# A change to a kernel

A Trainium2 kernel in raw Bass. Each change is traced through the code before it is run; then its result is given, and at the end why.

## The inputs

From the reference program:

~~~python
kernel_name = 'mk_vit_tower_d1_tok_img768_r4_afa6cb'
~~~

The reference program's inputs, by name, type and shape:

~~~text
x: float32 [8, 3, 128, 128]
L0_tok_ln_gamma: float32 [3840]
L0_tok_ln_beta: float32 [3840]
L0_tok_w: float32 [3840, 192]
L0_tok_b: float32 [192]
L0_attn_qkv_w: float32 [576, 192]
L0_attn_qkv_b: float32 [576]
L0_attn_out_w: float32 [192, 192]
L0_attn_out_b: float32 [192]
L0_ffn_router_w: float32 [8, 192]
L0_ffn_w1: float32 [8, 192, 768]
L0_ffn_b1: float32 [8, 768]
L0_ffn_w2: float32 [8, 768, 192]
L0_ffn_b2: float32 [8, 192]
~~~

## The kernel

This version passes the check below. Parts that the changes do not touch are left out, as marked.

~~~python
from contextlib import ExitStack
import concourse.bass as bass
from concourse import mybir
F32 = mybir.dt.float32
F32R = mybir.dt.float32r
U32 = mybir.dt.uint32
ALU = mybir.AluOpType
ACT = mybir.ActivationFunctionType
AX_X = mybir.AxisListType.X
P = 128
PATCH = 16
LN_EPS = 1e-5
HEADS = 12
STRIDE = 8
NEG = -1e30
def vit_tower(nc, x, tok_gamma, tok_beta, tok_w, tok_b, qkv_w, qkv_b, out_w, out_b,
              router_w, w1, b1, w2, b2, out):
    B, C, IMG, _ = x.shape
    D = tok_w.shape[1]
    E, _, F = w1.shape
    GRID = IMG // PATCH
    S = GRID * GRID
    T = B * S
    TT = T // P
    HD = D // HEADS
    NK = S // STRIDE
    SHIFTS = 5
    FEAT = SHIFTS * C * PATCH * PATCH
    QR = PATCH // 2
    REM = D - P
    FC = F // P
    SPAN = 3 * D + D + E
    OUT0, ROUT0 = 3 * D, 4 * D
    WROWS = 96
    HALO = 112
    NX = 8
    LMH = 2 * D + 2
    HIGH0 = D + 2
    STAGE = 2 * F + FC * D
    assert (D, HD, S, T, E, F) == (192, 16, 64, 512, 8, 768)
    with ExitStack() as ctx:
        def sb(name, shape, dt=F32):
            return ctx.enter_context(nc.sbuf_tensor(name, shape, dt))
        def sem(name):
            return ctx.enter_context(nc.semaphore(name))
        ps = ctx.enter_context(nc.psum_tensor("ps", [P, 8, 512], F32))
# ... lines 47 to 67 left out
        early = sb("early", [P, C * QR * IMG + 2 * GRID * HALO])
# ... lines 69 to 73 left out
        shifted = sb("shifted", [P, SHIFTS * 2 * C * D])
# ... lines 75 to 96 left out
        qkvb_row = sb("qkvb_row", [P, 3 * D])
# ... lines 98 to 105 left out
        raw = sb("raw", [P, 9 * 2 * P])
# ... lines 107 to 116 left out
        rs = sb("rs", [P, 2, TT])
        norm = sb("norm", [P, TT * 2 * P])
        n1 = n2 = norm[:, :].rearrange("p (t n) -> p t n", t=TT)
        tiles = [a.rearrange("p (w q x) -> p w q x", w=GRID, q=QR)
                 for a in (stage0[:, 0:TT * 2 * P], stage0[:, TT * 2 * P:2 * TT * 2 * P], norm[:, :])]
        nt = sb("nt", [P, 4, T], F32R)
        kv = shifted[:, 0:TT * 4 * D].rearrange("p (t s n) -> p t s n", t=TT, s=2)
        vbd = shifted[:, TT * 4 * D:TT * 4 * D + B * D].rearrange("p (b n) -> p b n", b=B)
        qtok = shifted[:, TT * 4 * D + B * D:TT * 4 * D + B * D + TT * D].rearrange("p (t n) -> p t n", t=TT)
        G, TG = 2, 2 * P
        kb = early[:, STAGE:STAGE + 8 * D].rearrange("p (t s n) -> p t s n", t=TT, s=2)
        qb = raw[:, 4 * D:8 * D].rearrange("p (t n) -> p t n", t=TT)
        prod = halo[:, 0:4 * D].rearrange("p (r s n) -> p r s n", r=2, s=2)
        part_sum = [a.rearrange("p (r t n) -> p r t n", r=2, t=2) for a in (halo[:, 4 * D:8 * D], raw[:, 8 * D:12 * D])]
        ptsb = halo[0:WROWS, 3 * T:4 * T]
        qt = sq[:, 0, :, :]
        kts = sq[:, 1, 0, 0:2 * S].rearrange("p (k n) -> p k n", k=2)
        kbd_a = sq[:, 1, 1, :].rearrange("p (b g j) -> p b g j", b=B, g=8)
        kbd_b = sq[:, 2, 0, 0:B * 4 * NK].rearrange("p (b g j) -> p b g j", b=B, g=4)
        NS = NK + 2
        sc = sb("sc", [P, TT, NS, HEADS])
# ... lines 138 to 148 left out
        NG = 4
# ... lines 150 to 176 left out
        s_bn, s_mv, s_ve, s_rs, s_n = (sem(n) for n in ("s_bn", "s_mv", "s_ve", "s_rs", "s_n"))
        s_hb, s_vssb = sem("s_hb"), sem("s_vssb")
        s_tile = [sem(f"s_tile{c}") for c in range(C)]
        s_nt, s_nhi, s_nlo = sem("s_nt"), sem("s_nhi"), sem("s_nlo")
        s_qt, s_qtsb, s_kbd = sem("s_qt"), sem("s_qtsb"), sem("s_kbd")
        s_vps, s_vbd = sem("s_vps"), sem("s_vbd")
        s_tok, s_kvsb = sem("s_tok"), sem("s_kvsb")
        s_kb, s_prod, s_near, s_sps, s_sc, s_mx, s_sub, s_exp = (
            sem(n) for n in ("s_kb", "s_prod", "s_near", "s_sps", "s_sc", "s_mx", "s_sub", "s_exp"))
        s_rden, s_ptps, s_pt, s_pv, s_pvn, s_o = (
            sem(n) for n in ("s_rden", "s_ptps", "s_pt", "s_pv", "s_pvn", "s_o"))
        s_ao = sem("s_ao")
        s_at, s_ahi, s_alo, s_op, s_h2 = (sem(n) for n in ("s_at", "s_ahi", "s_alo", "s_op", "s_h2"))
        s_n2t, s_n2hi, s_n2lo = sem("s_n2t"), sem("s_n2hi"), sem("s_n2lo")
        s_rt, s_gmax, s_gsub, s_gexp, s_gtop, s_gidx, s_goh, s_gden, s_gate = (
# ... lines 192 to 206 left out
        XB = [1, 2, 3, 4, 5, 6]
        HB = [1, 2, 3, 4]
        WB = [5, 6, 5, 6]
        EMB0, SQB, UB, BETAB = 1, 7, 0, 7
        BETA0 = 300
        SQ0 = 256
        NTB, QB, KB, VB, SB = (5, 6), 7, 6, (6, 0, 1, 2), 7
        PTB, PVB, ATB, OB, N2B = (6, 2), (0, 1), (3, 4), (5, 6), (7, 4)
        RB = 5
        EARLY = 2
        LAG = 3
        HPB = [0, 1, 2, 3]
        GTB = HPB[(2 * FC - LAG - 1) % 4]
        AB = [4, 5, 6, 7]
        WGROUPS = [(0, 0, 4, 0), (1, 0, 4, 0), (0, 4, 4, 384), (1, 4, 4, 384)]
        XGROUPS = 2 * C
        def gather_halo(eng, k):
            px = img.rearrange("p c q (w x) -> p w c q x", x=PATCH)
            g = nc.vector
            q_edge = QR - 1 if k == 0 else 0
            g.tensor_copy(halo_g[:, k, 1:GRID, 0:3 * QR].rearrange("p w (c q) -> p w c q", c=C),
                          px[:, 0:GRID - 1, :, :, PATCH - 1]).then_inc(s_gather, 1)
            g.tensor_copy(halo_g[:, k, 0:GRID - 1, 3 * QR:6 * QR].rearrange("p w (c q) -> p w c q", c=C),
                          px[:, 1:GRID, :, :, 0]).then_inc(s_gather, 1)
            g.tensor_copy(halo_g[:, k, :, 64:HALO].rearrange("p w (c x) -> p w c x", c=C),
                          px[:, :, :, q_edge, :]).then_inc(s_gather, 1)
        GATHERS = 3
        def retile(copy_op, c):
            copy_op(tiles[c], img[:, c].rearrange("p q (w x) -> p w q x", x=PATCH)).then_inc(s_tile[c], 1)
        def split_low(pool, e, slot):
# ... lines 237 to 242 left out
            nc.gpsimd.tensor_tensor(ws[REM:P, W1R:W1R + F], st[REM:P, F:2 * F],
                                    ws[REM:P, W1R:W1R + F].bitcast(F32), ALU.subtract).then_inc(s_w1lo, 1)
            pool.wait_ge(s_w1lo, e + 1)
            pool.wait_ge(s_w2hi, e * 2 + 2)
            w2v = ws[:, W2S:].rearrange("p (c n) -> p c n", c=FC)
            nc.gpsimd.tensor_tensor(w2v[:, :, 0:D], st[:, 2 * F:].rearrange("p (c n) -> p c n", c=FC),
                                    w2v[:, :, D:].bitcast(F32), ALU.subtract).then_inc(s_w2lo, 1)
        def copy(o, a):
            return nc.scalar.activation(o, a, ACT.Copy)
        def split_high(slot, part):
            st, ws = staged[slot], wsplit[slot]
            if part < 2:
                to = (W1H, W1R)[part]
                copy(ws[:, to:to + F], st[:, part * F:(part + 1) * F]).then_inc(s_w1hi, 1)
            else:
                c = slice((part - 2) * FC // 2, (part - 1) * FC // 2)
                copy(ws[:, W2S:].rearrange("p (c n) -> p c n", c=FC)[:, c, D:],
                     st[:, 2 * F:].rearrange("p (c n) -> p c n", c=FC)[:, c]).then_inc(s_w2hi, 1)
        def small_dmas(sp):
            def every(ap):
                return ap.unsqueeze(0).broadcast_to([P, ap.shape[0]])
# ... lines 264 to 267 left out
            sp.dma_start(tokb_row[:], every(tok_b)).then_inc(d_rows, 16)
            sp.dma_start(qkvb_row[:], every(qkv_b)).then_inc(d_rows, 16)
            sp.dma_start(outb_row[:], every(out_b)).then_inc(d_rows, 16)
            for n, (o, m) in enumerate(((0, P), (P, REM), (D, P), (D + P, REM))):
                sp.dma_start(bqk[0:m, n:n + 1], qkv_b[o:o + m].unsqueeze(1),
                             allow_slow_non_contiguous=True).then_inc(d_bqk, 16)
            sp.dma_start(b2sb[:], b2).then_inc(d_bqk, 16)
        SMALL_DMAS, BQK_DMAS = 4, 5
        def triple(dst, x_of, w_of, x_stationary):
            order = ((0, 0), (0, 1), (1, 0), (2, 2), (3, 2)) if x_stationary else \
                ((0, 0), (1, 0), (0, 1), (2, 2), (3, 2))
            for n, (a, b) in enumerate(order):
                lhs, rhs = (x_of(a), w_of(b)) if x_stationary else (w_of(b), x_of(a))
                mm = nc.tensor.matmul(dst, lhs, rhs, start=(n == 0), stop=(n == 4))
            return mm
        HALO_W_DMAS = 3 * C
        def load_expert(sp, e, slot):
            st = staged[slot]
            w1e, w2e = w1[bass.ds(e, 1)], w2[bass.ds(e, 1)]
            sp.dma_start(st[:, 0:F], w1e[:, 0:P, :].rearrange("o p f -> (o p) f")).then_inc(d_stage[slot], 16)
            for half in range(2):
                sp.dma_start(st[half * REM:half * REM + REM, F:2 * F],
                             w1e[:, P:D, :].rearrange("o p f -> (o p) f")).then_inc(d_stage[slot], 16)
            sp.dma_start(st[:, 2 * F:].rearrange("p (c n) -> p c n", c=FC),
                         w2e.rearrange("o (c p) n -> (o p) c n", p=P)).then_inc(d_stage[slot], 16)
        STAGE_DMAS = 4
        @block.sync
        def _(sp):
# ... lines 296 to 299 left out
            OFF = [0, 1, -1, PATCH, -PATCH]
# ... lines 301 to 316 left out
            small_dmas(sp)
            sp.wait_ge(s_xt, XGROUPS)
            load_expert(sp, 0, 0)
            sp.wait_ge(s_ht, 4)
            load_expert(sp, 1, 1)
            for t in range(TT):
                sp.wait_ge(s_kvsb, 2 * t + 1)
                if t == 0:
                    sp.wait_ge(s_first, 1)
                sp.dma_start(kv[1:P, t, 1], kv[0:P - 1, t, 0]).then_inc(d_prev[t], 16)
                if t > 0:
                    sp.dma_start(kv[0:1, t, 1], kv[P - 1:P, t - 1, 0]).then_inc(d_prev[t], 16)
            with sp.Fori(1, E // 2) as i:
                for slot in range(2):
# ... lines 331 to 339 left out
        def _(pool):
            nc.gpsimd.memset(gb_nat[:, :, 2, :], 1.0).then_inc(c_ones, 1)
            step = [0]
            def then(ins):
                step[0] += 1
                ins.then_inc(c_pool, 1)
                pool.wait_ge(c_pool, step[0])
# ... lines 347 to 413 left out
            pool.wait_ge(s_merge, 2 * C * SHIFTS)
            nc.gpsimd.memset(kv[0:1, 0, 1], 0.0).then_inc(s_first, 1)
            def rstd(which, g):
                pool.wait_ge(s_ve, which * G + g + 1)
                nc.gpsimd.tensor_tensor(rs[:, which, 2 * g:2 * g + 2], ve[:, which, 2 * g:2 * g + 2],
                                        neg_half[:, 0:2], ALU.pow).then_inc(s_rs, 1)
            pool.wait_ge(c_ones, 3)
            for g in range(G):
                ts = slice(2 * g, 2 * g + 2)
                pool.wait_ge(s_stat, g + 1)
                nc.gpsimd.tensor_tensor(st4[:, 5, ts], st4[:, 4, ts], neg_half[:, ts], ALU.pow).then_inc(s_pow, 1)
                if g == 0:
                    rstd(0, 0)
# ... lines 427 to 432 left out
            def near_values(g):
                ts = slice(2 * g, 2 * g + 2)
                pool.wait_ge(s_exp, g + 1)
                for s in range(2):
                    nc.gpsimd.tensor_tensor(part_sum[g][:, s].rearrange("p t (g d) -> p t g d", d=HD),
                                            kv[:, ts, s, D:].rearrange("p t (g d) -> p t g d", d=HD),
                                            pr[:, ts, NK + s].unsqueeze(3).broadcast_to([P, 2, HEADS, HD]),
                                            ALU.mult).then_inc(s_nvp, 1)
                pool.wait_ge(s_nvp, 2 * g + 2)
                nc.gpsimd.tensor_tensor(part_sum[g][:, 0], part_sum[g][:, 0], part_sum[g][:, 1],
                                        ALU.add).then_inc(s_nv, 1)
            for t in range(TT):
                pool.wait_ge(s_kvsb, 2 * t + 1)
                nc.gpsimd.tensor_tensor(kb[:, t, 0], kv[:, t, 0, 0:D], qkvb_row[:, D:2 * D], ALU.add).then_inc(s_kb, 1)
                pool.wait_ge(s_kvsb, 2 * t + 2)
                nc.gpsimd.tensor_tensor(qb[:, t], qtok[:, t], qkvb_row[:, 0:D], ALU.add).then_inc(s_kb, 1)
                pool.wait_ge(d_prev[t], 16 * (1 if t == 0 else 2))
                nc.gpsimd.tensor_tensor(kb[:, t, 1], kv[:, t, 1, 0:D], qkvb_row[:, D:2 * D], ALU.add).then_inc(s_kb, 1)
            near_values(0)
            near_values(1)
            rstd(1, 0)
            rstd(1, 1)
            pool.wait_ge(c_euler, 1)
            pool.wait_ge(s_gsub, 1)
# ... lines 457 to 462 left out
        def _(act):
# ... lines 464 to 480 left out
            for k in range(2):
                for wh in range(2):
                    act.wait_ge(s_ht, 2 * k + wh + 1)
                    src = ps[:, HB[2 * k + wh], :].rearrange("p (w b y h) -> p h b y w", w=4, b=B, h=2)
                    dst = x_halo[:, k].rearrange("p (b y w) -> p b y w", b=B, y=GRID)[:, :, :, 4 * wh:4 * wh + 4]
                    copy(dst[0:64], src[0:64, k]).then_inc(s_hcopy, 1)
                    to, of = ((1, 0), (0, 1))[k]
                    rows = GRID - 1
                    copy(dst[64:HALO, :, to:to + rows], src[64:HALO, 1 - k, :, of:of + rows]).then_inc(s_hcopy, 1)
            act.wait_ge(s_hcopy, 8)
            act.wait_ge(s_hedge, 2)
            copy(xh[0:HALO, 2 * C:NX], x_halo[0:HALO]).then_inc(s_hhi, 1)
            nc.scalar.activation(sq_halo[0:HALO], x_halo[0:HALO], ACT.Square).then_inc(s_hsq, 1)
            act.wait_ge(d_small, 16 * SMALL_DMAS)
            copy(wraw[:, 0:8, D:], wraw[:, 0:8, P:D]).then_inc(s_wdup, 1)
            copy(wraw[0:E, 8, D:], wraw[0:E, 8, P:D]).then_inc(s_wdup, 1)
            for half in range(2):
                act.wait_ge(s_merge, C * SHIFTS * (half + 1))
                copy(wlmh[:, half * C:half * C + C, HIGH0:], w_sum[:, half]).then_inc(s_whi, 1)
            act.wait_ge(s_merge, 2 * C * SHIFTS + 2)
            copy(wlmh[0:HALO, 2 * C:NX, HIGH0:], wm_halo[0:HALO]).then_inc(s_whi, 1)
            for n, (rem, _, _, col) in enumerate(WGROUPS):
                act.wait_ge(s_watps, n + 1)
                width = 384 if col == 0 else SPAN - 384
                copy(wat[:, 2 if rem else 0, col:col + width], ps[:, WB[n], 0:width]).then_inc(s_wathi, 1)
                if n == 1:
                    act.wait_ge(d_stage[0], 16 * STAGE_DMAS)
                    split_high(0, 0)
                    split_high(0, 1)
            copy(b1t[:], ps[:, WB[3], 400:400 + E * FC]).then_inc(s_wathi, 1)
            split_high(0, 2)
            split_high(0, 3)
            act.wait_ge(s_emb, 1)
            copy(u_part[:], ps[:, UB, 0:D]).then_inc(s_u, 1)
            def high_parts(g, ps_ready, banks, dst, done):
                act.wait_ge(ps_ready, g + 1)
                copy(dst[:, 0:4:2, g * TG:(g + 1) * TG],
                     ps[:, banks[g], :].rearrange("p (k t) -> p k t", k=2)).then_inc(done, 1)
            def transposed_q(g):
                cols = slice(g * TG, (g + 1) * TG)
                act.wait_ge(s_qt, g + 1)
                nc.scalar.activation(qt[:, 0, cols], ps[:, QB, 0:TG], ACT.Identity, bias=bqk[:, 0:1]).then_inc(s_qtsb, 1)
                nc.scalar.activation(qt[0:REM, 1, cols], ps[0:REM, QB, TG:2 * TG], ACT.Identity,
                                     bias=bqk[0:REM, 1:2]).then_inc(s_qtsb, 1)
            def token_major(t):
                b0 = 3 * (t % 2)
                act.wait_ge(s_tok, t + 1)
                copy(kv[:, t, 0], ps[:, b0, 0:2 * D]).then_inc(s_kvsb, 1)
                copy(qtok[:, t], ps[:, b0 + 2, 0:D]).then_inc(s_kvsb, 1)
            def exponentials(g):
                act.wait_ge(s_sub, g + 1)
                nc.scalar.activation(pr[:, 2 * g:2 * g + 2], sc[:, 2 * g:2 * g + 2], ACT.Exp,
                                     scale=float(HD) ** -0.5).then_inc(s_exp, 1)
            def transposed_p(g):
                act.wait_ge(s_ptps, g + 1)
                copy(ptsb[:, g * TG:(g + 1) * TG], ps[0:WROWS, PTB[g], 0:TG]).then_inc(s_pt, 1)
            def last_columns_again(which, g, dst):
                for t in (2 * g, 2 * g + 1):
                    act.wait_ge(s_n, which * TT + t + 1)
                    copy(dst[:, t, D:], dst[:, t, P:D]).then_inc(s_ndup, 1)
            last_columns_again(0, 0, n1)
            high_parts(0, s_nt, NTB, nt, s_nhi)
# ... lines 543 to 547 left out
            act.wait_ge(s_kst, 1)
            nc.scalar.activation(kts[:, 0], ps[:, KB, 0:S], ACT.Identity, bias=bqk[:, 2:3]).then_inc(s_ktsb, 1)
            nc.scalar.activation(kts[0:REM, 1], ps[0:REM, KB, S:2 * S], ACT.Identity,
                                 bias=bqk[0:REM, 3:4]).then_inc(s_ktsb, 1)
            copy(v_s[:], ps[0:S, KB, 2 * S:2 * S + D]).then_inc(s_vssb, 1)
            token_major(1)
            transposed_q(1)
            token_major(2)
            token_major(3)
            exponentials(0)
            transposed_p(0)
            exponentials(1)
            transposed_p(1)
            high_parts(0, s_at, ATB, aot, s_ahi)
            high_parts(1, s_at, ATB, aot, s_ahi)
            for g in range(G):
# ... lines 564 to 566 left out
            def pair(i, last):
                for j in range(2 * FC):
# ... lines 569 to 572 left out
                    act.wait_ge(s_gelu, k + 1)
                    copy(g_hi[:, j % NG], gf[:, j % NG]).then_inc(s_ghi, 1)
                    if last and slot == 1:
                        continue
# ... lines 577 to 584 left out
        def _(pe):
# ... lines 586 to 589 left out
            def shift(n):
                return band[:, BAND0 + n:BAND0 + n + P]
# ... lines 592 to 635 left out
            def rows(ch):
                return slice(0, P if ch < 2 * C else HALO)
            def embed(ch, t):
                tok = slice(t * P, (t + 1) * P)
                nc.tensor.matmul(ps[:, EMB0 + t, 0:LMH], xh[rows(ch), ch, tok], wlmh[rows(ch), ch, :],
                                 start=(ch == 0), stop=False)
                return nc.tensor.matmul(ps[:, EMB0 + t, D:LMH], xl[rows(ch), ch, tok], wlmh[rows(ch), ch, D:],
                                        start=False, stop=(ch == NX - 1))
            def weight_sums(ch):
                return nc.tensor.matmul(ps[:, UB, 0:LMH], ones_r[rows(ch), :], wlmh[rows(ch), ch, :],
                                        start=(ch == 0), stop=(ch == NX - 1))
# ... lines 647 to 709 left out
            def transposes(g, src, ready, count, banks, done, again=None):
                for r in range(2):
                    for n in range(2):
                        t = 2 * g + n
                        if r == 0:
                            pe.wait_ge(ready, count(t))
                        elif again:
                            pe.wait_ge(again, count(t))
                        mm = nc.tensor.transpose(ps[:, banks[g], r * TG + n * P:r * TG + (n + 1) * P],
                                                 src[:, t, r * P:(r + 1) * P], ident)
                mm.then_inc(done, 1)
            pe.wait_ge(s_watlo, 4)
            pe.wait_ge(s_wathi, 5)
            def nx(cols):
                return lambda a: nt[:, a, cols]
            def wx_(cols):
                return lambda b: wat[:, b, cols]
            def transposed_q(g):
                cols = slice(g * TG, (g + 1) * TG)
                triple(ps[:, QB, 0:TG], nx(cols), wx_(slice(0, P)), False)
                triple(ps[:, QB, TG:2 * TG], nx(cols), wx_(slice(P, 2 * P)), False).then_inc(s_qt, 1)
            def token_major(t):
                b0 = 3 * (t % 2)
                if t >= 2:
                    pe.wait_ge(s_kvsb, 2 * (t - 1))
                own = slice(t * P, (t + 1) * P)
                triple(ps[:, b0, 0:2 * D], nx(own), wx_(slice(D, 3 * D)), True)
                triple(ps[:, b0 + 2, 0:D], nx(own), wx_(slice(0, D)), True).then_inc(s_tok, 1)
            transposes(0, n1, s_n, lambda t: t + 1, NTB, s_nt, s_ndup)
            pe.wait_ge(s_stat, 1)
            pe.wait_ge(s_urow, 2)
            pe.wait_ge(s_nhi, 1)
            pe.wait_ge(s_nlo, 1)
            transposed_q(0)
# ... lines 744 to 750 left out
            triple(ps[:, KB, S:2 * S], nx(strided), wx_(slice(D + P, D + 2 * P)), False)
            triple(ps[0:S, KB, 2 * S:2 * S + D], nx(strided), wx_(slice(2 * D, 3 * D)), True).then_inc(s_kst, 1)
            pe.wait_ge(s_h, TT)
            token_major(1)
            pe.wait_ge(s_qtsb, 2)
            transposed_q(1)
            token_major(2)
            token_major(3)
            pe.wait_ge(s_qtsb, 4)
            pe.wait_ge(s_kbd, 2)
            for b in range(B):
                tok = slice(b * S, (b + 1) * S)
                rows = slice(b % 2 * S, (b % 2 + 1) * S)
                c0 = b // 2 * HEADS * NK
                nc.tensor.matmul(ps[rows, SB, c0:c0 + 64], qt[:, 0, tok],
                                 kbd_a[:, b].rearrange("p g j -> p (g j)"), start=True, stop=True)
                mm = nc.tensor.matmul(ps[rows, SB, c0 + 64:c0 + 96], qt[0:REM, 1, tok],
                                      kbd_b[0:REM, b].rearrange("p g j -> p (g j)"), start=True, stop=True)
            mm.then_inc(s_sps, 1)
            pe.wait_ge(s_vssb, 1)
            for n in range(TT):
                if n == 1:
                    pe.wait_ge(s_kvsb, 6)
                for b in (2 * n, 2 * n + 1):
                    mm = nc.tensor.matmul(ps[0:WROWS, VB[n], (b % 2) * D:(b % 2 + 1) * D],
                                          key_rep[:, b].rearrange("p j g -> p (j g)"), v_s[:], start=True, stop=True)
                mm.then_inc(s_vps, 1)
            for g in range(G):
                pe.wait_ge(s_vbd, 2 * g + 2)
                pe.wait_ge(s_exp, g + 1)
                for n in range(2):
                    mm = nc.tensor.transpose(ps[0:WROWS, PTB[g], n * P:(n + 1) * P],
                                             pr[:, 2 * g + n, 0:NK].rearrange("p j g -> p (j g)"), ident)
                mm.then_inc(s_ptps, 1)
                pe.wait_ge(s_pt, g + 1)
                for b in range(4 * g, 4 * g + 4):
                    n = b // 2 % 2
                    mm = nc.tensor.matmul(ps[b % 2 * S:(b % 2 + 1) * S, PVB[g], n * D:(n + 1) * D],
                                          ptsb[:, b * S:(b + 1) * S], vbd[0:WROWS, b], start=True, stop=True)
                mm.then_inc(s_pv, 1)
            pe.wait_ge(s_kvsb, 8)
            for g in range(G):
                transposes(g, ao, s_ao, lambda t: t // 2 + 1, ATB, s_at)
            for g in range(G):
                pe.wait_ge(s_ahi, g + 1)
                pe.wait_ge(s_alo, g + 1)
                for n in range(2):
# ... lines 798 to 802 left out
            def layer1(i, j):
                ws = wsplit[j // FC]
                c0 = (j % FC) * P
                if j % FC == 0:
                    pe.wait_ge(s_w1m, i * 2 + j // FC + 1)
                    pe.wait_ge(s_w1lo, i * 2 + j // FC + 1)
                triple(ps[:, HPB[j % 4], :], lambda a: n2t[:, a, :],
                       lambda b: ws[:, offs[b] + c0:offs[b] + c0 + P], False).then_inc(s_mm1, 1)
            def layer2(i, j):
                f, slot = j % FC, j // FC
# ... lines 813 to 847 left out
            def gated_biases():
                for t in range(TT):
                    nc.tensor.matmul(ps[:, HPB[t // 2], (t % 2) * D:(t % 2 + 1) * D], gt[:, t], b2sb[:],
                                     start=True, stop=True).then_inc(s_b2, 1)
            def steps(i, last):
                for j in range(2 * FC):
# ... lines 854 to 873 left out
        def _(dve):
            def tt(o, a, b, op):
                return nc.vector.tensor_tensor(o, a, b, op)
# ... lines 877 to 907 left out
                def part(tensor):
                    return tensor[:, c:2 * C:C, :].rearrange("p k (r w) -> p k r w", w=GRID)[
                        :, :, :, 4 * wh:4 * wh + 4]
# ... lines 911 to 950 left out
            def link(ins):
                n_chain[0] += 1
                ins.then_inc(s_dve, 1)
                dve.wait_ge(s_dve, n_chain[0])
# ... lines 955 to 957 left out
            def small_low_parts(groups):
                for n in groups:
                    rem, _, _, col = WGROUPS[n]
                    width = 384 if col == 0 else SPAN - 384
                    dve.wait_ge(s_wathi, n + 1 + (n == 3))
                    rows = slice(REM, P) if rem else slice(0, P)
                    tt(wat[rows, 2 if rem else 1, col:col + width], ps[rows, WB[n], 0:width],
                       wat[rows, 2 if rem else 0, col:col + width].bitcast(F32), ALU.subtract).then_inc(s_watlo, 1)
            def beta_rows(s, count):
                last = C - 1
                for half, c, before in ((1, last, 2), (1, 0, 4), (0, last, 2), (1, 1, 4)):
                    src, bet = wsh[:, s, half, c * D:(c + 1) * D], gb[:, half, s, C + c:C + c + 1]
                    if s == 0 and half == 1:
                        ins = nc.vector.tensor_scalar(w_beta[:, c], src, bet, None, ALU.mult)
                    else:
                        dve.wait_ge(s_wbeta, count + 1 - before)
                        ins = nc.vector.scalar_tensor_tensor(out=w_beta[:, c], in0=src, scalar=bet, in1=w_beta[:, c],
                                                             op0=ALU.mult, op1=ALU.add)
                    ins.then_inc(s_wbeta, 1)
                    count += 1
# ... lines 978 to 989 left out
            def bias():
                dve.wait_ge(s_beta, 1)
                dve.wait_ge(d_rows, 16 * 3)
                link(tt(bias_row[:], ps[:, BETAB, 0:D], tokb_row[:], ALU.add))
                tt(bias_row[:], ps[:, BETAB, BETA0:BETA0 + D], bias_row[:], ALU.add).then_inc(s_urow, 1)
            def patch_statistics(g):
                ts = slice(2 * g, 2 * g + 2)
                dve.wait_ge(s_emb, g + 2)
                link(nc.vector.tensor_scalar(st4[:, 0, ts].unsqueeze(2), ps[:, EMB0 + 2 * g:EMB0 + 2 * g + 2, D:D + 1],
                                             -1.0 / FEAT, None, ALU.mult))
                dve.wait_ge(s_meansq, 1)
                link(tt(st4[:, 2, ts], st4[:, 0, ts], st4[:, 0, ts], ALU.mult))
                link(tt(st4[:, 3, ts], st4[:, 1, ts], st4[:, 2, ts], ALU.subtract))
                nc.vector.tensor_scalar(st4[:, 4, ts], st4[:, 3, ts], LN_EPS, None, ALU.add).then_inc(s_stat, 1)
            def less_mean(g):
                for t in (2 * g, 2 * g + 1):
                    nc.vector.scalar_tensor_tensor(out=t_a[:, t], in0=u_sum[:], scalar=st4[:, 0, t:t + 1],
                                                   in1=ps[:, EMB0 + t, HIGH0:LMH], op0=ALU.mult,
                                                   op1=ALU.add).then_inc(s_t1, 1)
                for t in (2 * g, 2 * g + 1):
                    dve.wait_ge(s_t1, t + 1)
                    tt(t_a[:, t], t_a[:, t], ps[:, EMB0 + t, 0:D], ALU.add).then_inc(s_t2, 1)
            def embedding(g):
                dve.wait_ge(s_pow, g + 1)
                for t in (2 * g, 2 * g + 1):
                    dve.wait_ge(s_t2, t + 1)
                    nc.vector.scalar_tensor_tensor(out=h[:, t], in0=t_a[:, t], scalar=st4[:, 5, t:t + 1],
                                                   in1=bias_row[:], op0=ALU.mult, op1=ALU.add).then_inc(s_h, 1)
            def statistics(which, g, src, ready, count):
                for t in (2 * g, 2 * g + 1):
                    dve.wait_ge(ready, count(t))
                    nc.vector.bn_stats(bn[:, which, t], src[:, t]).then_inc(s_bn, 1)
                for t in (2 * g, 2 * g + 1):
                    dve.wait_ge(s_bn, which * TT + t + 1)
                    nc.vector.bn_aggr(mv[:, which, t], bn[:, which, t]).then_inc(s_mv, 1)
                dve.wait_ge(s_mv, which * TT + 2 * g + 2)
                nc.vector.tensor_scalar(ve[:, which, 2 * g:2 * g + 2].unsqueeze(2), mv[:, which, 2 * g:2 * g + 2, 1:2],
                                        LN_EPS, None, ALU.add).then_inc(s_ve, 1)
            def normalised(which, g, src, dst):
                dve.wait_ge(s_rs, which * G + g + 1)
                for t in (2 * g, 2 * g + 1):
                    nc.vector.tensor_scalar(dst[:, t, 0:D], src[:, t], mv[:, which, t, 0:1],
                                            rs[:, which, t:t + 1], ALU.subtract, ALU.mult).then_inc(s_n, 1)
            def low_parts(g, hi_ready, banks, dst, done):
                dve.wait_ge(hi_ready, g + 1)
                cols = slice(g * TG, (g + 1) * TG)
                tt(dst[:, 1:4:2, cols], ps[:, banks[g], :].rearrange("p (k t) -> p k t", k=2),
                   dst[:, 0:4:2, cols].bitcast(F32), ALU.subtract).then_inc(done, 1)
# ... lines 1038 to 1046 left out
            normalised(0, 0, h, n1)
            embedding(1)
            low_parts(0, s_nhi, NTB, nt, s_nlo)
            statistics(0, 1, h, s_h, lambda t: t + 1)
            normalised(0, 1, h, n1)
            low_parts(1, s_nhi, NTB, nt, s_nlo)
            def near_scores(t):
                dve.wait_ge(s_kb, 3 * t + 3)
                r = t % 2
                tt(prod[:, r], kb[:, t], qb[:, t].unsqueeze(1).broadcast_to([P, 2, D]),
                   ALU.mult).then_inc(s_prod, 1)
                dve.wait_ge(s_prod, t + 1)
                nc.vector.tensor_reduce(sc[:, t, NK:],
                                        prod[:, r].rearrange("p s (g d) -> p s g d", d=HD), AX_X,
                                        ALU.add).then_inc(s_near, 1)
            def key_blocks():
                dve.wait_ge(s_ktsb, 2)
                for kbd, m, n, gs_ in ((kbd_a, P, 0, 8), (kbd_b, REM, 1, 4)):
                    tt(kbd[0:m],
                       kts[0:m, n].rearrange("p (b j) -> p b j", b=B).unsqueeze(2).broadcast_to([m, B, gs_, NK]),
                       head_of_row[0:m, 0:gs_].unsqueeze(1).unsqueeze(3).broadcast_to([m, B, gs_, NK]),
                       ALU.mult).then_inc(s_kbd, 1)
            def v_blocks(n):
                dve.wait_ge(s_vps, n + 1)
                tt(vbd[0:WROWS, 2 * n:2 * n + 2].rearrange("p b (g d) -> p b g d", d=HD),
                   ps[0:WROWS, VB[n], 0:2 * D].rearrange("p (b g d) -> p b g d", b=2, d=HD),
                   head_of_key[0:WROWS, :].unsqueeze(1).unsqueeze(3).broadcast_to([WROWS, 2, HEADS, HD]),
                   ALU.mult).then_inc(s_vbd, 1)
            def scores(g):
                ts = slice(2 * g, 2 * g + 2)
                m4 = mask[:, :].unsqueeze(1).unsqueeze(3).broadcast_to([P, 2, NS, HEADS])
                dve.wait_ge(s_sps, 1)
                dve.wait_ge(s_near, 2 * g + 2)
                tt(sc[:, ts, 0:NK], ps[:, SB, g * 2 * HEADS * NK:(g + 1) * 2 * HEADS * NK]
                   .rearrange("p (t g j) -> p t j g", t=2, j=NK), m4[:, :, 0:NK], ALU.add).then_inc(s_sc, 1)
                tt(sc[:, ts, NK:], sc[:, ts, NK:], m4[:, :, NK:], ALU.add).then_inc(s_sc, 1)
                dve.wait_ge(s_sc, 2 * g + 2)
                nc.vector.tensor_reduce(mx[:, ts], sc[:, ts].rearrange("p t s g -> p t g s"), AX_X,
                                        ALU.max).then_inc(s_mx, 1)
                dve.wait_ge(s_mx, g + 1)
                tt(sc[:, ts], sc[:, ts], mx[:, ts].unsqueeze(2).broadcast_to([P, 2, NS, HEADS]),
                   ALU.subtract).then_inc(s_sub, 1)
            def denominators(g):
                ts = slice(2 * g, 2 * g + 2)
                dve.wait_ge(s_exp, g + 1)
                link(nc.vector.tensor_reduce(den[:, ts], pr[:, ts].rearrange("p t s g -> p t g s"), AX_X, ALU.add))
                nc.vector.reciprocal(rden[:, ts], den[:, ts]).then_inc(s_rden, 1)
            def outputs(g):
                ts = slice(2 * g, 2 * g + 2)
                acc_g = part_sum[g]
                dve.wait_ge(s_pv, g + 1)
                dve.wait_ge(s_nv, g + 1)
                tt(acc_g[:, 1], acc_g[:, 0], ps[:, PVB[g], 0:2 * D].rearrange("p (t n) -> p t n", t=2),
                   ALU.add).then_inc(s_pvn, 1)
                dve.wait_ge(s_pvn, g + 1)
                dve.wait_ge(s_rden, g + 1)
                link(tt(acc_g[:, 0].rearrange("p t (g d) -> p t g d", d=HD),
                        acc_g[:, 1].rearrange("p t (g d) -> p t g d", d=HD),
                        rden[:, ts].unsqueeze(3).broadcast_to([P, 2, HEADS, HD]), ALU.mult))
                bias_v = qkvb_row[:, 2 * D:].unsqueeze(1).broadcast_to([P, 2, D])
                tt(ao[:, ts, 0:D], acc_g[:, 0], bias_v, ALU.add)
                tt(ao[:, ts, D:], acc_g[:, 0, :, P:D], bias_v[:, :, P:D], ALU.add).then_inc(s_ao, 1)
            key_blocks()
            near_scores(0)
            near_scores(1)
            scores(0)
            v_blocks(0)
            v_blocks(1)
            near_scores(2)
            near_scores(3)
            scores(1)
            v_blocks(2)
            v_blocks(3)
            denominators(0)
            outputs(0)
            denominators(1)
            outputs(1)
            low_parts(0, s_ahi, ATB, aot, s_alo)
            low_parts(1, s_ahi, ATB, aot, s_alo)
            def residual(g):
                dve.wait_ge(s_hb, 1)
                dve.wait_ge(s_op, g + 1)
                ts = slice(2 * g, 2 * g + 2)
                tt(h2[:, ts], hb[:, ts], ps[:, OB[g], 0:2 * D].rearrange("p (t n) -> p t n", t=2),
                   ALU.add).then_inc(s_h2, 1)
                statistics(1, g, h2, s_h2, lambda t: t // 2 + 1)
# ... lines 1133 to 1138 left out
            def two_largest():
                dve.wait_ge(s_rt, 1)
                nc.vector.tensor_copy(lg[:, :, :], ps[:, 7, 0:TT * E].rearrange("p (t e) -> p t e", t=TT))\
                    .then_inc(s_acc, TT)
                dve.wait_ge(s_acc, TT)
                for t in range(TT):
                    nc.vector.max(top[:, t], lg[:, t]).then_inc(s_gtop, 1)
                dve.wait_ge(s_gtop, TT)
                tt(gs[:, 0], top[:, :, 1], top[:, :, 0], ALU.subtract).then_inc(s_gsub, 1)
            def their_experts():
                for t in range(TT):
                    nc.vector.max_index(topi[:, t], top[:, t], lg[:, t]).then_inc(s_gidx, 1)
                dve.wait_ge(s_gidx, TT)
                link(nc.vector.tensor_copy(topf[:], topi[:]))
                iota3 = iota_e[:, :].unsqueeze(1).broadcast_to([P, TT, E])
                for n in range(2):
                    link(tt(oh[:, n], iota3, topf[:, :, n:n + 1].broadcast_to([P, TT, E]), ALU.is_equal))
            def gate_values():
                dve.wait_ge(s_gexp, 1)
                link(nc.vector.tensor_scalar(gs[:, 0], gs[:, 1], 1.0, None, ALU.add))
                link(nc.vector.reciprocal(gs[:, 2], gs[:, 0]))
                link(tt(gs[:, 3], gs[:, 1], gs[:, 2], ALU.mult))
                for n in range(2):
                    link(tt(oh[:, n], oh[:, n], gs[:, 2 + n].unsqueeze(2).broadcast_to([P, TT, E]), ALU.mult))
                tt(gates[:], oh[:, 0], oh[:, 1], ALU.add).then_inc(s_gate, 1)
                dve.wait_ge(s_gate, 1)
            def add_biases():
                dve.wait_ge(s_gtps, 1)
                nc.vector.tensor_copy(gt[:], ps[0:E, GTB, :].rearrange("e (t p) -> e t p", t=TT)).then_inc(s_gt, 1)
                for t in range(TT):
                    dve.wait_ge(s_b2, t // 2 * 2 + 2)
                    tt(acc[:, t], acc[:, t], ps[:, HPB[t // 2], (t % 2) * D:(t % 2 + 1) * D],
                       ALU.add).then_inc(s_b2add, 1)
                dve.wait_ge(s_b2add, TT)
            def low_hidden(i, j):
                dve.wait_ge(s_ghi, i * (2 * FC) + j + 1)
                tt(g_lo[:, j % NG], gf[:, j % NG], g_hi[:, j % NG].bitcast(F32), ALU.subtract).then_inc(s_glo, 1)
            def add_expert(e):
                for t0 in range(0, TT, 2):
                    for t in (t0, t0 + 1):
                        dve.wait_ge(s_mm2, e * (FC * TT) + (FC - 1) * TT + t + 1)
                        nc.vector.scalar_tensor_tensor(out=t_a[:, t], in0=ps[:, AB[t], 0:D],
                                                       scalar=gates[:, t, bass.ds(e, 1)], in1=acc[:, t],
                                                       op0=ALU.mult, op1=ALU.add).then_inc(s_evl, 1)
                    for t in (t0, t0 + 1):
                        dve.wait_ge(s_evl, e * TT + t + 1)
                        nc.vector.scalar_tensor_tensor(out=acc[:, t], in0=ps[:, AB[t], D:2 * D],
                                                       scalar=gates[:, t, bass.ds(e, 1)], in1=t_a[:, t],
                                                       op0=ALU.mult, op1=ALU.add).then_inc(s_acc, 1)
            def pair(i, last):
                for slot in range(2):
                    for j in range(LAG, FC + LAG):
                        if j == FC + LAG - 2:
                            if last and slot == 1:
                                add_biases()
                            add_expert(i * 2 + slot)
                        if not (last and slot == 1 and j >= FC):
                            low_hidden(i, slot * FC + j)
# ... lines 1197 to 1207 left out
_INS = ["x", "L0_tok_ln_gamma", "L0_tok_ln_beta", "L0_tok_w", "L0_tok_b", "L0_attn_qkv_w", "L0_attn_qkv_b",
        "L0_attn_out_w", "L0_attn_out_b", "L0_ffn_router_w", "L0_ffn_w1", "L0_ffn_b1", "L0_ffn_w2", "L0_ffn_b2"]
def kernel(**inputs):
# ... lines 1211 to 1215 left out
    for name in _INS:
        a = np.ascontiguousarray(inputs[name])
        arrays[f"in_{name}"] = a
        args.append(nc.dram_tensor(f"in_{name}", a.shape, mybir.dt.from_np(a.dtype), kind="ExternalInput").ap())
# ... lines 1220 to 1222 left out
    out = nc.dram_tensor("out", (b, s, d), F32, kind="ExternalOutput").ap()
# ... lines 1224 to 1227 left out
~~~

## The check

Each version is built for the chip and then run in the instruction-level simulator with its race detector on. The run must end, and the outputs must be finite and agree with the reference within bounds. A version can fail by a data race, a semaphore race, a deadlock, NaN or inf, wrong values, a read of memory that it has not written, or a refusal by the build. The simulator fills memory that was never written with NaN and refuses most reads of bytes that still belong to an earlier tile. The race detector takes semaphore waits and drains, with what follows from them, as order. Queue order serves between TensorE's matmuls and transposes, except in the row-tile case below; on another engine it does not order a compute instruction's write after an earlier compute instruction's read, whatever the distance. It also counts as data races, when nothing orders them, two engines on one PSUM bank and 32-partition quadrant, reads included; two matmuls from different row tiles of one tiling mode into one bank and quadrant; and two Pool instructions in which different Q7 cores both read or both write the same 16 partitions, the cores being counted from each operand's start partition. A wait on an engine's compute instruction covers its earlier compute instructions. Most reads of SBUF or PSUM bytes last written under another tensor's name are refused, padding included.

## Change 1, to the kernel above

~~~diff
--- before.py
+++ after.py
@@ -120,12 +120,10 @@
         tiles = [a.rearrange("p (w q x) -> p w q x", w=GRID, q=QR)
                  for a in (stage0[:, 0:TT * 2 * P], stage0[:, TT * 2 * P:2 * TT * 2 * P], norm[:, :])]
         nt = sb("nt", [P, 4, T], F32R)
-        kv = shifted[:, 0:TT * 4 * D].rearrange("p (t s n) -> p t s n", t=TT, s=2)
-        vbd = shifted[:, TT * 4 * D:TT * 4 * D + B * D].rearrange("p (b n) -> p b n", b=B)
-        qtok = shifted[:, TT * 4 * D + B * D:TT * 4 * D + B * D + TT * D].rearrange("p (t n) -> p t n", t=TT)
+        qkv = shifted[:, 0:TT * 5 * D].rearrange("p (t n) -> p t n", t=TT)
+        kv = qkv[:, :, D:].rearrange("p t (s n) -> p t s n", s=2)
+        vbd = shifted[:, TT * 5 * D:TT * 5 * D + B * D].rearrange("p (b n) -> p b n", b=B)
         G, TG = 2, 2 * P
-        kb = early[:, STAGE:STAGE + 8 * D].rearrange("p (t s n) -> p t s n", t=TT, s=2)
-        qb = raw[:, 4 * D:8 * D].rearrange("p (t n) -> p t n", t=TT)
         prod = halo[:, 0:4 * D].rearrange("p (r s n) -> p r s n", r=2, s=2)
         part_sum = [a.rearrange("p (r t n) -> p r t n", r=2, t=2) for a in (halo[:, 4 * D:8 * D], raw[:, 8 * D:12 * D])]
         ptsb = halo[0:WROWS, 3 * T:4 * T]
@@ -180,9 +178,9 @@
         s_nt, s_nhi, s_nlo = sem("s_nt"), sem("s_nhi"), sem("s_nlo")
         s_qt, s_qtsb, s_kbd = sem("s_qt"), sem("s_qtsb"), sem("s_kbd")
         s_vps, s_vbd = sem("s_vps"), sem("s_vbd")
-        s_tok, s_kvsb = sem("s_tok"), sem("s_kvsb")
-        s_kb, s_prod, s_near, s_sps, s_sc, s_mx, s_sub, s_exp = (
-            sem(n) for n in ("s_kb", "s_prod", "s_near", "s_sps", "s_sc", "s_mx", "s_sub", "s_exp"))
+        s_tok, s_vtok, s_qk = sem("s_tok"), sem("s_vtok"), sem("s_qk")
+        s_prod, s_near, s_sps, s_sc, s_mx, s_sub, s_exp = (
+            sem(n) for n in ("s_prod", "s_near", "s_sps", "s_sc", "s_mx", "s_sub", "s_exp"))
         s_rden, s_ptps, s_pt, s_pv, s_pvn, s_o = (
             sem(n) for n in ("s_rden", "s_ptps", "s_pt", "s_pv", "s_pvn", "s_o"))
         s_ao = sem("s_ao")
@@ -210,7 +208,7 @@
         EMB0, SQB, UB, BETAB = 1, 7, 0, 7
         BETA0 = 300
         SQ0 = 256
-        NTB, QB, KB, VB, SB = (5, 6), 7, 6, (6, 0, 1, 2), 7
+        NTB, QB, KB, VB, SB = (5, 6), 7, 6, (6, 1, 7, 3), 4
         PTB, PVB, ATB, OB, N2B = (6, 2), (0, 1), (3, 4), (5, 6), (7, 4)
         RB = 5
         EARLY = 2
@@ -320,7 +318,8 @@
             sp.wait_ge(s_ht, 4)
             load_expert(sp, 1, 1)
             for t in range(TT):
-                sp.wait_ge(s_kvsb, 2 * t + 1)
+                sp.wait_ge(s_qk, t + 1)
+                sp.wait_ge(s_vtok, t + 1)
                 if t == 0:
                     sp.wait_ge(s_first, 1)
                 sp.dma_start(kv[1:P, t, 1], kv[0:P - 1, t, 0]).then_inc(d_prev[t], 16)
@@ -442,12 +441,14 @@
                 nc.gpsimd.tensor_tensor(part_sum[g][:, 0], part_sum[g][:, 0], part_sum[g][:, 1],
                                         ALU.add).then_inc(s_nv, 1)
             for t in range(TT):
-                pool.wait_ge(s_kvsb, 2 * t + 1)
-                nc.gpsimd.tensor_tensor(kb[:, t, 0], kv[:, t, 0, 0:D], qkvb_row[:, D:2 * D], ALU.add).then_inc(s_kb, 1)
-                pool.wait_ge(s_kvsb, 2 * t + 2)
-                nc.gpsimd.tensor_tensor(qb[:, t], qtok[:, t], qkvb_row[:, 0:D], ALU.add).then_inc(s_kb, 1)
+                pool.wait_ge(s_qk, t + 1)
                 pool.wait_ge(d_prev[t], 16 * (1 if t == 0 else 2))
-                nc.gpsimd.tensor_tensor(kb[:, t, 1], kv[:, t, 1, 0:D], qkvb_row[:, D:2 * D], ALU.add).then_inc(s_kb, 1)
+                if t >= 2:
+                    pool.wait_ge(s_near, t - 1)
+                nc.gpsimd.tensor_tensor(prod[:, t % 2], kv[:, t, :, 0:D],
+                                        qkv[:, t, 0:D].unsqueeze(1).broadcast_to([P, 2, D]),
+                                        ALU.mult).then_inc(s_prod, 1)
+            pool.wait_ge(s_vtok, TT)
             near_values(0)
             near_values(1)
             rstd(1, 0)
@@ -523,10 +524,8 @@
                 nc.scalar.activation(qt[0:REM, 1, cols], ps[0:REM, QB, TG:2 * TG], ACT.Identity,
                                      bias=bqk[0:REM, 1:2]).then_inc(s_qtsb, 1)
             def token_major(t):
-                b0 = 3 * (t % 2)
                 act.wait_ge(s_tok, t + 1)
-                copy(kv[:, t, 0], ps[:, b0, 0:2 * D]).then_inc(s_kvsb, 1)
-                copy(qtok[:, t], ps[:, b0 + 2, 0:D]).then_inc(s_kvsb, 1)
+                copy(kv[:, t, 0, D:], ps[:, 3 * (t % 2) + 2, 0:D]).then_inc(s_vtok, 1)
             def exponentials(g):
                 act.wait_ge(s_sub, g + 1)
                 nc.scalar.activation(pr[:, 2 * g:2 * g + 2], sc[:, 2 * g:2 * g + 2], ACT.Exp,
@@ -553,8 +552,8 @@
             token_major(1)
             transposed_q(1)
             token_major(2)
+            exponentials(0)
             token_major(3)
-            exponentials(0)
             transposed_p(0)
             exponentials(1)
             transposed_p(1)
@@ -731,10 +730,11 @@
             def token_major(t):
                 b0 = 3 * (t % 2)
                 if t >= 2:
-                    pe.wait_ge(s_kvsb, 2 * (t - 1))
+                    pe.wait_ge(s_qk, t - 1)
+                    pe.wait_ge(s_vtok, t - 1)
                 own = slice(t * P, (t + 1) * P)
-                triple(ps[:, b0, 0:2 * D], nx(own), wx_(slice(D, 3 * D)), True)
-                triple(ps[:, b0 + 2, 0:D], nx(own), wx_(slice(0, D)), True).then_inc(s_tok, 1)
+                triple(ps[:, b0, 0:2 * D], nx(own), wx_(slice(0, 2 * D)), True)
+                triple(ps[:, b0 + 2, 0:D], nx(own), wx_(slice(2 * D, 3 * D)), True).then_inc(s_tok, 1)
             transposes(0, n1, s_n, lambda t: t + 1, NTB, s_nt, s_ndup)
             pe.wait_ge(s_stat, 1)
             pe.wait_ge(s_urow, 2)
@@ -754,27 +754,34 @@
             token_major(1)
             pe.wait_ge(s_qtsb, 2)
             transposed_q(1)
-            token_major(2)
-            token_major(3)
-            pe.wait_ge(s_qtsb, 4)
-            pe.wait_ge(s_kbd, 2)
-            for b in range(B):
-                tok = slice(b * S, (b + 1) * S)
-                rows = slice(b % 2 * S, (b % 2 + 1) * S)
-                c0 = b // 2 * HEADS * NK
-                nc.tensor.matmul(ps[rows, SB, c0:c0 + 64], qt[:, 0, tok],
-                                 kbd_a[:, b].rearrange("p g j -> p (g j)"), start=True, stop=True)
-                mm = nc.tensor.matmul(ps[rows, SB, c0 + 64:c0 + 96], qt[0:REM, 1, tok],
-                                      kbd_b[0:REM, b].rearrange("p g j -> p (g j)"), start=True, stop=True)
-            mm.then_inc(s_sps, 1)
-            pe.wait_ge(s_vssb, 1)
-            for n in range(TT):
-                if n == 1:
-                    pe.wait_ge(s_kvsb, 6)
+            def strided_scores(g):
+                pe.wait_ge(s_qtsb, 2 * g + 2)
+                pe.wait_ge(s_kbd, 2)
+                for b in range(4 * g, 4 * g + 4):
+                    tok = slice(b * S, (b + 1) * S)
+                    rows = slice(b % 2 * S, (b % 2 + 1) * S)
+                    c0 = b // 2 * HEADS * NK
+                    nc.tensor.matmul(ps[rows, SB, c0:c0 + 64], qt[:, 0, tok],
+                                     kbd_a[:, b].rearrange("p g j -> p (g j)"), start=True, stop=True)
+                    mm = nc.tensor.matmul(ps[rows, SB, c0 + 64:c0 + 96], qt[0:REM, 1, tok],
+                                          kbd_b[0:REM, b].rearrange("p g j -> p (g j)"), start=True, stop=True)
+                mm.then_inc(s_sps, 1)
+            def repeated_v(n):
                 for b in (2 * n, 2 * n + 1):
                     mm = nc.tensor.matmul(ps[0:WROWS, VB[n], (b % 2) * D:(b % 2 + 1) * D],
                                           key_rep[:, b].rearrange("p j g -> p (j g)"), v_s[:], start=True, stop=True)
                 mm.then_inc(s_vps, 1)
+            strided_scores(0)
+            pe.wait_ge(s_vssb, 1)
+            repeated_v(0)
+            repeated_v(1)
+            token_major(2)
+            token_major(3)
+            strided_scores(1)
+            repeated_v(2)
+            pe.wait_ge(s_qk, TT)
+            pe.wait_ge(s_vtok, TT)
+            repeated_v(3)
             for g in range(G):
                 pe.wait_ge(s_vbd, 2 * g + 2)
                 pe.wait_ge(s_exp, g + 1)
@@ -788,7 +795,6 @@
                     mm = nc.tensor.matmul(ps[b % 2 * S:(b % 2 + 1) * S, PVB[g], n * D:(n + 1) * D],
                                           ptsb[:, b * S:(b + 1) * S], vbd[0:WROWS, b], start=True, stop=True)
                 mm.then_inc(s_pv, 1)
-            pe.wait_ge(s_kvsb, 8)
             for g in range(G):
                 transposes(g, ao, s_ao, lambda t: t // 2 + 1, ATB, s_at)
             for g in range(G):
@@ -1050,14 +1056,13 @@
             statistics(0, 1, h, s_h, lambda t: t + 1)
             normalised(0, 1, h, n1)
             low_parts(1, s_nhi, NTB, nt, s_nlo)
+            def biased_q_k(t):
+                dve.wait_ge(s_tok, t + 1)
+                tt(qkv[:, t, 0:2 * D], ps[:, 3 * (t % 2), 0:2 * D], qkvb_row[:, 0:2 * D], ALU.add).then_inc(s_qk, 1)
             def near_scores(t):
-                dve.wait_ge(s_kb, 3 * t + 3)
-                r = t % 2
-                tt(prod[:, r], kb[:, t], qb[:, t].unsqueeze(1).broadcast_to([P, 2, D]),
-                   ALU.mult).then_inc(s_prod, 1)
                 dve.wait_ge(s_prod, t + 1)
                 nc.vector.tensor_reduce(sc[:, t, NK:],
-                                        prod[:, r].rearrange("p s (g d) -> p s g d", d=HD), AX_X,
+                                        prod[:, t % 2].rearrange("p s (g d) -> p s g d", d=HD), AX_X,
                                         ALU.add).then_inc(s_near, 1)
             def key_blocks():
                 dve.wait_ge(s_ktsb, 2)
@@ -1075,7 +1080,7 @@
             def scores(g):
                 ts = slice(2 * g, 2 * g + 2)
                 m4 = mask[:, :].unsqueeze(1).unsqueeze(3).broadcast_to([P, 2, NS, HEADS])
-                dve.wait_ge(s_sps, 1)
+                dve.wait_ge(s_sps, g + 1)
                 dve.wait_ge(s_near, 2 * g + 2)
                 tt(sc[:, ts, 0:NK], ps[:, SB, g * 2 * HEADS * NK:(g + 1) * 2 * HEADS * NK]
                    .rearrange("p (t g j) -> p t j g", t=2, j=NK), m4[:, :, 0:NK], ALU.add).then_inc(s_sc, 1)
@@ -1106,17 +1111,21 @@
                 bias_v = qkvb_row[:, 2 * D:].unsqueeze(1).broadcast_to([P, 2, D])
                 tt(ao[:, ts, 0:D], acc_g[:, 0], bias_v, ALU.add)
                 tt(ao[:, ts, D:], acc_g[:, 0, :, P:D], bias_v[:, :, P:D], ALU.add).then_inc(s_ao, 1)
+            biased_q_k(0)
             key_blocks()
+            biased_q_k(1)
             near_scores(0)
+            v_blocks(0)
             near_scores(1)
             scores(0)
-            v_blocks(0)
+            biased_q_k(2)
             v_blocks(1)
+            biased_q_k(3)
+            v_blocks(2)
             near_scores(2)
+            v_blocks(3)
             near_scores(3)
             scores(1)
-            v_blocks(2)
-            v_blocks(3)
             denominators(0)
             outputs(0)
             denominators(1)
~~~

### Trace

1. The diff, hunk by hunk.
 - Views: `qkv` takes `shifted[0:3840]` with 960 columns a tile. `kv` becomes a view inside it, `vbd` moves to 3840:5376, and `kb`, `qb`, `qtok` go.
 - Semaphores: `s_kvsb` and `s_kb` go; `s_vtok` and `s_qk` come.
 - Banks: `VB` (6, 0, 1, 2) becomes (6, 1, 7, 3); `SB` goes from 7 to 4.
 - SP: the `d_prev` DMAs wait on `s_qk` and `s_vtok`.
 - Pool: one multiply a tile into `prod[:, t % 2]` replaces three adds.
 - ACT: `token_major` copies only v; `exponentials(0)` moves ahead of `token_major(3)`.
 - PE: `token_major` writes q and k to bank b0 and v to b0 + 2. Scores are split into `strided_scores(g)`, each with its own `s_sps` increment. The `repeated_v` calls are interleaved, and the `s_kvsb` wait of 8 is gone.
 - DVE: `biased_q_k(t)` is new, `scores(g)` waits `s_sps` at g + 1, and the calls are reordered.

2. Views. `shifted` has 5 * 2 * 3 * 192 = 5760 columns. `qkv` ends at 4 * 960 = 3840 and `vbd` at 3840 + 1536 = 5376, so both fit. `qkv[:, :, D:]` leaves 768 columns, split by s=2 into 384, so `kv[:, t, 0, 0:D]` is `qkv` columns 192:384 (k) and `kv[:, t, 0, D:]` is 384:576 (v). `biased_q_k` writes 0:384 and ACT writes 384:576. The neighbour copy fills 576:960. Every byte of a tile has a writer.

3. Biases. q and k get `qkvb_row[:, 0:2 * D]` from DVE, whose earlier `bias()` definition waits `d_rows` at 48; its call is left out. The product operands are therefore the biased ones, as `kb` and `qb` were. The v bias is still added in `outputs`. For token 0 the neighbour k is now 0 instead of the bias. Does that reach the result? The mask contents are left out, but position 0 has no predecessor and `NEG` exists for that purpose. Nothing printed makes it a fault.

4. Pool multiply. For t = 0 it waits `s_qk` 1 and `d_prev[0]` 16. SP issued that DMA after `s_first`, `s_qk` 1 and `s_vtok` 1, so q, k and the previous row are all present. For t = 2 it waits `s_near` 1, meaning `near_scores(0)` has read slot 0; for t = 3, `s_near` 2. The operands are all SBUF, which suits the engine. `prod` covers `halo[0:768]`, apart from `part_sum[0]` at 768:1536 and `ptsb` at 1536:2048. The wait `s_vtok` TT comes before `near_values`.

5. Liveness.
 - PE `token_major(2)` needs `s_qk` 1 and `s_vtok` 1; `token_major(3)` needs 2 and 2. DVE gives `s_qk` 2 after `key_blocks`, which needs only `s_ktsb`.
 - DVE then needs `s_prod` 1, `s_vps` 1, `s_prod` 2 and `s_sps` 1. All of them come from work ahead of PE `token_major(2)`.
 - ACT `exponentials(0)` needs `s_sub` 1 from `scores(0)`, which does not need ACT's `token_major(3)`.
 - `repeated_v(3)` needs `s_qk` 4, and `biased_q_k(3)` comes after `v_blocks(1)`, which needs `s_vps` 2, already given. `v_blocks(3)` stands after `biased_q_k(3)`.
 No cycle appears in the printed calls.

6. Bank reuse outside `SB`.
 - Bank 6: `repeated_v(0)` follows `s_vssb` 1, ACT's last read of `KB`. `PTB[0]` follows `s_vbd` 2, so after `v_blocks(0)`.
 - Bank 1: `repeated_v(1)` follows `s_h` TT, after the embedding reads. `PVB[1]` follows `s_vbd` 4.
 - Bank 7: `repeated_v(2)` follows `s_qtsb` 4, ACT's last `QB` read.
 - Bank 3: `repeated_v(3)` follows `s_qk` 4, DVE's read of tile 3. `ATB[0]` follows `s_vbd` 4.
 - Bank 2: `PTB[1]` follows `s_vtok` 4, and bank 0 as `PVB[0]` follows `s_qk` 4.
 Each of these reuses has a wait.

7. Bank 4, first use. `strided_scores(0)` writes `ps[rows, SB, ...]` with `SB` = 4, formerly embedding bank EMB0 + 3. The wait `pe.wait_ge(s_h, TT)` comes after DVE's `less_mean(1)` reads, since `embedding(1)` waits on `s_t2`. Closed.

8. Bank 4, second use. Can `strided_scores(1)` run while `scores(0)` reads the bank? For g = 0, b runs 0..3, so c0 is 0 or 96 and the columns are 0:192. For g = 1, b runs 4..7, so c0 is 192 or 288 and the columns are 192:384. Rows are 0:64 and 64:128, so both groups touch all four quadrants. `scores(0)` on DVE reads columns 0:192 on 128 partitions after `dve.wait_ge(s_sps, g + 1)`, which is 1. The columns are disjoint, but bank and quadrants are the same. The Trainium skill's PSUM page says that two engines on one bank and quadrant collide even at disjoint columns.

9. Order between those two, PE after DVE. Between `strided_scores(0)` and `strided_scores(1)` PE waits on `s_vssb` 1, `s_qk` 1, `s_vtok` 1, `s_qk` 2, `s_vtok` 2, `s_qtsb` 4 and `s_kbd` 2. `s_qk` 2 is raised by `biased_q_k(1)`, which DVE issues before `near_scores(0)` and so before `scores(0)`. `s_vtok` 2 and `s_qtsb` 4 are raised by ACT `token_major(1)` and `transposed_q(1)`, both ahead of `exponentials(0)`, the first ACT instruction that depends on `scores(0)`. PE's first waits that follow from the read are `s_qk` TT, where `biased_q_k(3)` comes after `scores(0)`, and later `s_exp`; both come after the second group of matmuls.

10. Order the other way, DVE after PE's second group. `scores(0)` waits `s_sps` 1 and `s_near` 2, which rest on `s_prod` 2, `d_prev[1]`, `s_qk` 2 and `s_vtok` 2; `v_blocks(0)` before it rests on `s_vps` 1. All of these come from `repeated_v(0)` or earlier on PE. None follows `strided_scores(1)`. In the earlier form one `s_sps` increment came after all eight batches, so the reads followed every write to the bank; the split removed that.

11. Remaining place: `strided_scores(1)` against `scores(1)` is ordered by `s_sps` 2, and `ATB[1]` = 4 is written after `s_exp` 2, hence after `scores(1)`.

12. Weighing. Nothing printed points to a hang, unwritten memory or a refused operand. The one fault is PE writing bank 4 for g = 1 with no order against DVE's read of bank 4 for g = 0, on all four quadrants. It does not depend on timing, because no wait exists in either direction. The forecast is a data race on that PSUM bank.

Verdict before the run: it fails with a data race (chance of passing: 4 in 100).

### Result

The version failed with a data race.

~~~text
PsumBankConflict: PSUM bank conflict (core 0): DVE READ(ps) and the earlier PE WRITE(ps) both use PSUM bank 4, partitions 0-31, and nothing orders them: the earlier instruction is PE instruction #274 and engine DVE is only synchronized with PE instructions through #251.
Prior Instruction I-1059 :  PE Matmult wait:S[s_kbd]>=2 out=[dt.float32@ps_set+2240:[[4096, 64], [1, 64]]] in=[dt.float32@sq_set+1792:[[3072, 128], [1, 64]], dt.float32@sq_set+256:[[3072, 128], [1, 64]]] start_tensor_calc=True stop_tensor_calc=True tile_size=(128, 64) tile_position=(0, 0) 
Current Instruction I-1890 : DVE TensorTensor wait:S[s_near]>=2 out=[dt.float32@sc_set:[[480, 128], [120, 2], [1, 96]]] in=[dt.float32@ps_set+2048:[[4096, 128], [96, 2], [1, 8], [8, 12]], dt.float32@mask_set:[[10, 128], [0, 2], [1, 8], [0, 12]]] op=AluOpType.add  update:S[s_sc]++1
~~~

## Trying a fix

Steps 8 to 10 found this: PE #274, `strided_scores(1)` behind `s_kbd` 2, writes bank 4; DVE I-1890, `scores(0)` behind `s_near` 2, reads it, synchronized only through #251. PE must wait for that read; `s_sc` 2 supplies it and keeps `SB`.

~~~diff
--- before.py
+++ after.py
@@ -778,4 +778,5 @@
             token_major(2)
             token_major(3)
+            pe.wait_ge(s_sc, 2)
             strided_scores(1)
             repeated_v(2)
~~~

`s_sc` 2 follows both additions of `scores(0)`, so the second group writes bank 4 only after the read. Further `s_sc` increments follow `s_sps` 2, hence the wait. No cycle: `scores(0)` needs `s_sps` 1, `s_vps` 1 and `s_prod` 2, all fed by PE work ahead of the wait, and `exponentials(0)` comes later. The remaining risk is a second race in a reused bank or view that the first hid, perhaps in left-out lines. Chance of passing: 88 in 100.

The patched version passed the check.

The pass confirms that a PE wait on `scores(0)` cures the race with banks, views, biases and call order kept. The patched version was not run on a chip. `s_sc` 1 already marks the PSUM read; 2 also waits for the SBUF-only addition, slightly more order than needed. Given up is the overlap of `strided_scores(1)`, and of the PE work queued behind it, with the two additions of `scores(0)` and with `near_scores(0)`, `v_blocks(0)` and `near_scores(1)` ahead of them; its maximum and subtraction come after `s_sc` 2 and may still overlap. The second race that the forecast allowed for did not show.

## Why change 1 failed

The deciding rule, in the check and in the Trainium skill's PSUM page, goes by bank and quadrant, not by address. Before the change `s_sps` was raised once, after all eight batches, so each DVE read of scores came after the last write of scores to their bank.

A run on a chip would go wrong when the two accesses overlap in time: that page measured collisions between TensorE writes and VectorE reads even at disjoint columns, with error 1004 and wrong reads.

The trace in hindsight. Steps 8 to 10 decided it, and they hold. Step 3 left the contents of the mask open, and step 5 spoke only of the printed calls; the failing run stopped too early to settle either. The patched version keeps the same views, biases and call order as the failing one, so its pass shows that neither doubt was a fault in this check.

To carry over. When one batch of matmuls with a single completion signal is split so that a reader may start after the first part, check whether the later part writes the same PSUM bank and quadrants. If it does, it needs an order against that reader; disjoint columns give no protection.
